# A change to a kernel

A Trainium2 kernel in raw Bass. Each change is traced through the code before it is run; then its result is given, and at the end why.

## The inputs

From the reference program:

~~~python
kernel_name = 'mk_vit_tower_d1_tok_img768_r4_592249'
~~~

The reference program's inputs, by name, type and shape:

~~~text
x: float32 [8, 3, 64, 64]
L0_tok_W0: float32 [64, 48]
L0_tok_b0: float32 [64]
L0_tok_W1: float32 [64, 192]
L0_tok_b1: float32 [64]
L0_tok_W2: float32 [64, 768]
L0_tok_b2: float32 [64]
L0_tok_Wf: float32 [192, 192]
L0_tok_bf: float32 [192]
L0_tok_idx0: int32 [4096]
L0_tok_idx1: int32 [1024]
L0_tok_idx2: int32 [256]
L0_attn_W_qkv: float32 [192, 576]
L0_attn_W_out: float32 [192, 192]
L0_attn_b_out: float32 [192]
L0_ffn_norm_scale: float32 [192]
L0_ffn_gate_w: float32 [16, 192]
L0_ffn_gate_b: float32 [16]
L0_ffn_mlp1_w: float32 [16, 768, 192]
L0_ffn_mlp1_b: float32 [16, 768]
L0_ffn_mlp2_w: float32 [16, 192, 384]
L0_ffn_mlp2_b: float32 [16, 192]
~~~

## The kernel

This version passes the check below. Parts that the changes do not touch are left out, as marked.

~~~python
import numpy as np
import concourse.bass as bass
from concourse import mybir
from contextlib import ExitStack
F32 = mybir.dt.float32
F16 = mybir.dt.float16
I32 = mybir.dt.int32
U32 = mybir.dt.uint32
ALU = mybir.AluOpType
ACT = mybir.ActivationFunctionType
AX = mybir.AxisListType
P = 128
NB, NTOK, D = 8, 256, 192
NT = NB * NTOK // P
ROWS = NB * NTOK
D1 = D - P
EMB, GP, CH = 64, 16, 3
# ... lines 18 to 22 left out
QW = 2 * P
NE, TOPK, HID = 16, 4, 384
QT = ROWS // P
TILES = ROWS * TOPK // P + NE - 1
STEPS = TILES
RING = 8
AHEAD = 6
TAB = STEPS + 1
ROWC = D1 + 5
# ... lines 32 to 38 stand in the diff
SQ = 2.0 ** 9
LN_EPS, RMS_EPS, ATT_EPS = 1e-5, 1e-5, 1e-6
LIMIT, ALPHA = 7.0, 1.702
SIGMAX = float(1.0 / (1.0 + np.exp(-np.float64(LIMIT * ALPHA))))
MAGIC = 1597463007.0
def build(nc, x0, x1, x2, idx, w0t, w1t, w2t, wft, bcol, wqk, wo, gw, gb, m1a, m1c, m2, sraw,
          c32, c16, p1, p2, out):
    with ExitStack() as ctx:
        def sb(name, shape, dt=F32):
            return ctx.enter_context(nc.sbuf_tensor(name, shape, dt))
        def sem(name):
            return ctx.enter_context(nc.semaphore(name))
        t_dram = nc.dram_tensor("t_dram", [ROWS + P, ROWT // 2], F32, kind="Internal").ap()
        acc_odd = nc.dram_tensor("acc_odd", [ROWS + P, D], F32, kind="Internal").ap()
        W1s = sb("W1s", [P, NE, 4, 2 * HID], F16)
        W2s = sb("W2s", [P, NE, 2, HC * D], F16)
        C32 = sb("C32", [P, 128 + ND0 + 16 + 2 + NT + NE + 1])
        C16 = sb("C16", [P, 128 * 3 + 256 + ND0 + 2 * NE + P], F16)
        srow_raw = sb("srow_raw", [P, 4])
        srow = sb("srow", [P, 3])
        ident, bmask = C32[:, 0:128], C32[:, 128:128 + ND0]
        c0 = 128 + ND0
        iota16, pcol, pcol_pad, idv = (C32[:, c0:c0 + NE], C32[:, c0 + 16:c0 + 17], C32[:, c0 + 17:c0 + 18],
                                       C32[:, c0 + 18:c0 + 18 + NT])
        emask, jcol = C32[:, c0 + 18 + NT:c0 + 18 + NT + NE], C32[:, c0 + 18 + NT + NE:c0 + 19 + NT + NE]
# ... lines 64 to 66 left out
        bcol16 = C16[0:ROWC, 640 + ND0 + 2 * NE:640 + ND0 + 2 * NE + P]
        idx_sb = sb("idx_sb", [P, 42], I32)
        WF0 = sb("WF0", [P, D])
        WF1 = sb("WF1", [D1 + 1, D])
        BC = sb("BC", [P, 2])
        WA = sb("WA", [P, 2 * (QW + 2 * D) + 2 * D])
        WQK = WA[:, 0:2 * (QW + 2 * D)].rearrange("p (k n) -> p k n", k=2)
        WO = WA[:, 2 * (QW + 2 * D):2 * (QW + 2 * D) + 2 * D].rearrange("p (k n) -> p k n", k=2)
        WQK16 = sb("WQK16", [P, 4, QW + 2 * D], F16)
        GW = sb("GW", [P, 2, NE])
        GS = sb("GS", [P, 2, NE])
        GS16 = sb("GS16", [P, 4, NE], F16)
        GB = sb("GB", [P, NE])
        lz = sb("lz", [P, 208])
        h_all = sb("h_all", [P, NT, D])
        RW = 11136
        R = sb("R", [P, RW])
        mark = [0]
        def carve(shape, dt=F32, parts=P):
            n = 1
            for k in shape:
                n *= k
            words = n if dt != F16 else n // 2
            a = mark[0]
            mark[0] += words
            assert mark[0] <= RW, mark[0]
            v = R[0:parts, a:a + words]
            if dt != F32:
                v = v.bitcast(dt)
            if len(shape) == 1:
                return v
# ... lines 98 to 114 stand in the diff
        o1 = carve([4, 64])
        o2 = carve([64])
        W0T = carve([64], parts=48)
        W1T = carve([2, 64], parts=96)
# ... lines 119 to 143 stand in the diff
        tpT = carve([2, 3, 256], F16)
        g_all = carve([NT, NE])
        Boh = WA[:, 0:1024].bitcast(F16).rearrange("p (n c) -> p n c", n=8)
        oh = WA[:, 1024:1280].rearrange("p (s t k e) -> p s t k e", s=2, t=2, k=TOPK)
        Aoh = carve([8, P], F16)
        mx8, ix8 = carve([2, 8]), carve([2, 8], U32)
        ixf, ew, es = carve([2, TOPK]), carve([2, 2, TOPK]), carve([2])
        ohw, combs = carve([2, TOPK, NE]), carve([2, 2, NE])
# ... lines 152 to 158 stand in the diff
        Ct, Cb = carve([2, 3, P], F16), carve([2, P], F16, parts=67)
        sg, lin, uu, av = (carve([2, HID]) for _ in range(4))
        ah, al = carve([2, HID], F16), carve([2, HID], F16)
        yv = carve([4, D])
        Li = sb("Li", [P, TAB], I32)
        tab = sb("tab", [1, P], I32)
        Grw = carve([RING * ROWT // 2])
        Gr = Grw.bitcast(F16).rearrange("p (s n) -> p s n", s=RING)
        Gr32 = Grw.rearrange("p (s n) -> p s n", s=RING)
        pairs = [ctx.enter_context(nc.psum_tensor(f"pair{k}", [P, 2, 512], F32)) for k in range(4)]
        bank = [pairs[(k + 1) // 2 % 4][:, (k + 1) % 2, :] for k in range(8)]
# ... lines 170 to 184 stand in the diff
        s_hn = sem("s_hn"); s_hh = sem("s_hn_high"); s_hr = sem("s_hn_rows"); s_hnt = sem("s_hn_transposed"); s_hnte = sem("s_hnT_copied")
        s_kv = sem("s_kv"); s_q = sem("s_q"); s_ke = sem("s_k_parts"); s_qe = sem("s_q_parts")
        s_phk = sem("s_phi_k"); s_phq = sem("s_phi_q")
        s_stt = sem("s_state"); s_kvm = sem("s_state_masked"); s_nd = sem("s_num_den"); s_atr = sem("s_att_rows"); s_att_t = sem("s_att_transposed")
        s_att = sem("s_attT_copied"); s_o = sem("s_attention_out"); s_h2 = sem("s_h2")
        s_tp = sem("s_tp"); s_th = sem("s_high_rows"); s_tpt = sem("s_tp_transposed"); s_tpte = sem("s_tpT_copied")
        s_ga = sem("s_gate"); s_row = sem("s_rows_ready"); s_rowd = [sem(f"s_rows_stored{k}") for k in range(2)]
        s_z = sem("s_zero_rows"); s_zd = sem("s_zeros_stored")
        s_mv = sem("s_second_statistics"); s_rr = sem("s_second_roots"); s_po = sem("s_gpsimd_chain")
        s_gs = sem("s_gate_weights_scaled"); s_gc = sem("s_gates_copied"); s_ah = sem("s_attention_weights_high"); s_al = sem("s_attention_weights_low")
        s_nx = sem("s_top_negated"); s_ex = sem("s_top_exp"); s_cb = sem("s_comb_ready"); s_cbd = [sem(f"s_comb_stored{k}") for k in range(2)]
        s_mr = sem("s_members"); s_ma = sem("s_members_summed"); s_rp = sem("s_rank"); s_ru = sem("s_rank_used"); s_sl = sem("s_slots")
        s_oha = sem("s_onehot_tile"); s_ohs = sem("s_onehot_scaled"); s_ohb = sem("s_onehot_row"); s_ohu = sem("s_onehot_used")
        s_sel = sem("s_selection"); s_la = sem("s_list_added"); s_li = sem("s_list_selected")
        s_base = sem("s_base"); s_based = sem("s_base_stored")
        s_tabt = sem("s_table_columns"); s_tabp = sem("s_table_row"); s_tab = sem("s_table_ready")
        s_gr = [sem(f"s_tile_gathered{k}") for k in range(RING)]
        s_tr = sem("s_tile_transposed"); s_tc = sem("s_tile_copied"); s_l1 = sem("s_hidden"); s_sg = sem("s_sigmoid")
        s_lin = sem("s_linear_clipped"); s_u = sem("s_gated"); s_a = sem("s_a"); s_at = sem("s_a_transposed"); s_ahi = sem("s_a_high"); s_alo = sem("s_a_low")
        s_l2 = sem("s_y"); s_y = sem("s_y_weighted"); s_sc = [sem(f"s_scattered{k}") for k in range(2)]
        s_fin = sem("s_final")
        block = ctx.enter_context(nc.Block())
        def wait(eng, s, v):
            if v > 0:
                eng.wait_ge(s, v)
        NCONST = 3 * 16
        @block.sync
        def _(sp):
            sp.dma_start(idx_sb[:, :], idx).then_inc(s_idx, 16)
# ... lines 214 to 248 stand in the diff
                if b < NB:
                    sp.wait_ge(s_row, b + 1)
                    sp.dma_start(tv[:, 2 * b:2 * b + 2, 0:D], rows32[:, b % 2, :, :]).then_inc(s_rowd[b % 2], 16)
                    sp.wait_ge(s_base, b + 1)
                    sp.dma_start(ov[:, 2 * b:2 * b + 2, :], h_all[:, 2 * b:2 * b + 2, :]).then_inc(s_based, 16)
                if b >= 1:
                    c = b - 1
                    sp.wait_ge(s_cb, c + 1)
                    sp.dma_start(tv[:, 2 * c:2 * c + 2, D:D + NE], combs[:, c % 2, :, :]).then_inc(s_cbd[c % 2], 16)
        def roots(eng, b, then):
# ... lines 259 to 263 left out
            then(eng.tensor_scalar(vv[:, p, 0, :], var, LN_EPS, None, ALU.add))
            then(eng.tensor_scalar(s0[:, 0:2], vv[:, p, 0, :], RMS_EPS, None, ALU.mult))
            then(eng.tensor_tensor(vv[:, p, 1, :], s0[:, 0:2], var, ALU.add))
            then(eng.tensor_scalar(y.bitcast(I32), v.bitcast(I32), -0.5, MAGIC, ALU.mult, ALU.add))
            for _ in range(3):
                then(eng.tensor_tensor(s0, y, y, ALU.mult))
                then(eng.tensor_tensor(s1, s0, v, ALU.mult))
                then(eng.tensor_scalar(s2, s1, -0.5, 1.5, ALU.mult, ALU.add))
# ... lines 272 to 274 left out
            eng.tensor_scalar(s2[:, 0:2], rr[:, p, 0, :], 1.0, None, ALU.add).then_inc(s_rr, 1)
        def onehot_row(eng, b):
            eng.wait_ge(s_sl, b + 1)
            wait(eng, s_ohu, b)
# ... lines 279 to 282 left out
        def _(po):
            po.memset(lz[:, :], 0.0).then_inc(s_z, 1)
            po.wait_ge(s_z, 1)
            po.memset(CT1[D1:D1 + 1, :], 1.0).then_inc(s_ms, 1)
            po.wait_ge(s_ms, 1)
            po.wait_ge(s_idx, 16)
            def take(dst, src, col, s):
                po.indirect_dma_start(out=dst, out_offset=None, in_=src,
                                      in_offset=bass.IndirectOffsetOnAxis(ap=idx_sb[:, col:col + 1], axis=0)).then_inc(s, 16)
# ... lines 292 to 299 left out
            po.wait_ge(s_he, NB)
            po.memset(vx[:, :, :, :], 1.0).then_inc(s_ms, 1)
            po.wait_ge(s_ms, 2)
            po.memset(attT[D1:D1 + 1, 1, :], 1.0).then_inc(s_ms, 1)
            po.wait_ge(s_ms, 3)
            po.memset(Mall[:, 0, :], 0.0).then_inc(s_ma, 1)
            def members(b):
                po.wait_ge(s_mr, b + 1)
                po.wait_ge(s_ma, 2 * b + 1)
                po.tensor_tensor(Mall[:, b + 1, :], Mall[:, b, :], Mx[:, 2 * b, :], ALU.add).then_inc(s_ma, 1)
                po.wait_ge(s_ma, 2 * b + 2)
                po.tensor_tensor(Mall[:, b + 1, :], Mall[:, b + 1, :], Mx[:, 2 * b + 1, :], ALU.add).then_inc(s_ma, 1)
# ... lines 312 to 316 left out
            for s in range(1, NB + 1):
                b = s - 1
                po.wait_ge(s_mv, b + 1)
                wait(po, s_row, b - 1)
                wait(po, s_base, b - 1)
# ... lines 322 to 332 left out
            po.wait_ge(s_zd, 16 * (NT + 3))
            def gather(t):
                po.indirect_dma_start(out=Gr32[:, t % RING, :], out_offset=None, in_=t_dram,
                                      in_offset=bass.IndirectOffsetOnAxis(ap=Li[:, t:t + 1], axis=0)).then_inc(s_gr[t % RING], 16)
            for t in range(AHEAD):
                gather(t)
                if t == 0:
                    po.memset(Cb[D1:67, :, :], 1.0).then_inc(s_ms, 1)
            po.wait_ge(s_based, 16 * NB)
            for t in range(STEPS):
                po.wait_ge(s_y, t + 1)
                wait(po, s_sc[t % 2], 16 * (t // 2))
                po.indirect_dma_start(out=(out, acc_odd)[t % 2],
                                      out_offset=bass.IndirectOffsetOnAxis(ap=Li[:, t:t + 1], axis=0),
                                      in_=yv[:, t % 4, :], in_offset=None, compute_op=ALU.add).then_inc(s_sc[t % 2], 16)
# ... lines 348 to 351 left out
            po.dma_start(out[0:ROWS, :], acc_odd[0:ROWS, :], accum_op=ALU.add, max_dma_last_dim=4096).then_inc(s_fin, 16)
            po.wait_ge(s_fin, 16)
        chain = {}
        def link(eng, ins):
            chain["n"] = chain.get("n", 0) + 1
            ins.then_inc(s_dv, 1)
            eng.wait_ge(s_dv, chain["n"])
        @block.vector
        def _(ve):
# ... lines 361 to 428 stand in the diff
            ve.wait_ge(s_ah, 1)
            ve.scalar_tensor_tensor(out=WQK16[:, 1, :], in0=WQK[:, 0, :], scalar=SQ, in1=WQK16[:, 0, :],
                                    op0=ALU.mult, op1=ALU.subtract)
            ve.scalar_tensor_tensor(out=WQK16[0:D1, 3, :], in0=WQK[0:D1, 1, :], scalar=SQ, in1=WQK16[0:D1, 2, :],
                                    op0=ALU.mult, op1=ALU.subtract)
            ve.scalar_tensor_tensor(out=GS16[:, 1, :], in0=GS[:, 0, :], scalar=SQ, in1=GS16[:, 0, :],
# ... lines 435 to 440 stand in the diff
                    link(ve, ve.tensor_tensor(s0, y, y, ALU.mult))
# ... lines 442 to 456 stand in the diff
                for j in range(2):
                    t = 2 * b + j
                    ins = ve.tensor_scalar(hn[:, j, :], h_all[:, t, :], mv[:, t, 0:1], rs1[:, t:t + 1],
                                           ALU.subtract, ALU.mult)
                ins.then_inc(s_hn, 1)
            def low_normal(b):
                p = b % 2
                ve.wait_ge(s_hh, b + 1)
                ve.tensor_tensor(hr[:, p, :, D:D + D1], hn[:, :, P:D], hr[:, p, :, P:D], ALU.subtract)
                ve.tensor_tensor(hr[:, p, :, D + D1:2 * D], hn[:, :, 0:P], hr[:, p, :, 0:P], ALU.subtract).then_inc(s_hr, 1)
            def phi_k(b):
                p = b % 2
                ve.wait_ge(s_ke, b + 1)
                wait(ve, s_stt, b - 1)
                ve.scalar_tensor_tensor(out=phk[:, p, :, :], in0=ek, scalar=1.0, in1=rk,
                                        op0=ALU.min, op1=ALU.add).then_inc(s_phk, 1)
            def phi_q(b):
                p = b % 2
                ve.wait_ge(s_qe, b + 1)
                wait(ve, s_nd, b)
                ve.scalar_tensor_tensor(out=phq.rearrange("p k n -> p (k n)"), in0=eq, scalar=1.0, in1=rq,
                                        op0=ALU.min, op1=ALU.add).then_inc(s_phq, 1)
            def mask_state(b):
                p = b % 2
                ve.wait_ge(s_stt, b + 1)
                wait(ve, s_nd, b)
                ve.tensor_tensor(kvm[:, 0:ND0], bank[4][:, 0:ND0], bmask, ALU.mult)
                ve.tensor_tensor(kvm[0:D1, ND0:NDW], bank[4][0:D1, ND0:NDW], bmask[0:D1, 0:NDW - ND0],
                                 ALU.mult).then_inc(s_kvm, 1)
            def divide(b):
# ... lines 487 to 490 left out
                link(ve, ve.tensor_scalar(z, nd[:, :, HD], ATT_EPS, None, ALU.add))
                link(ve, ve.reciprocal(z, z))
                wait(ve, s_att_t, b)
# ... lines 494 to 507 left out
            def second_norm(b):
                p = b % 2
                ve.wait_ge(s_rr, b + 1)
                wait(ve, s_th, b)
# ... lines 512 to 515 left out
            def low_rows(b):
# ... lines 517 to 519 left out
                ve.tensor_tensor(r2[:, :, D + D1:2 * D], tp[:, :, 0:P], r2[:, :, 0:P], ALU.subtract).then_inc(s_row, 1)
            def gates(b):
                ve.wait_ge(s_ga, b + 1)
                ve.scalar_tensor_tensor(out=g_all[:, 2 * b:2 * b + 2, :],
                                        in0=bank[7][:, 384:416].rearrange("p (t e) -> p t e", t=2), scalar=1.0 / SQ,
                                        in1=GB[:, :].rearrange("p (t e) -> p t e", t=1).broadcast_to([P, 2, NE]),
                                        op0=ALU.mult, op1=ALU.add).then_inc(s_gc, 1)
            full = [P, 2, TOPK, NE]
            def choose(b):
# ... lines 529 to 541 left out
                with nc.allow_low_precision(reason="sums of zeros and one one are exact"):
                    ve.tensor_reduce(Mx[:, 2 * b:2 * b + 2, :], oh[:, p].rearrange("p t k e -> p t e k"), AX.X,
                                     ALU.add).then_inc(s_mr, 1)
            def weights(b):
                p = b % 2
                ve.wait_ge(s_ex, b + 1)
                link(ve, ve.tensor_reduce(es[:, :], ew[:, p, :, :], AX.X, ALU.add))
                link(ve, ve.reciprocal(es[:, :], es[:, :]))
                link(ve, ve.scalar_tensor_tensor(out=ew[:, p, :, :], in0=ew[:, p, :, :], scalar=1.0 / (SA * S2),
                                                 in1=es[:, :].rearrange("p (t k) -> p t k", k=1).broadcast_to([P, 2, TOPK]),
                                                 op0=ALU.mult, op1=ALU.mult))
                link(ve, ve.tensor_tensor(ohw[:, :, :, :], oh[:, p],
                                          ew[:, p, :, :].rearrange("p t (k e) -> p t k e", e=1).broadcast_to(full), ALU.mult))
                wait(ve, s_cbd[p], 16 * (b // 2))
                ve.tensor_reduce(combs[:, p, :, :], ohw[:, :, :, :].rearrange("p t k e -> p t e k"), AX.X,
                                 ALU.add).then_inc(s_cb, 1)
                ve.wait_ge(s_cb, b + 1)
            def add_list(b):
# ... lines 560 to 563 left out
                elif b < NB - 1:
                    ve.wait_ge(s_la, b)
                    ve.tensor_tensor(Lsum, Lsum, part, ALU.add).then_inc(s_la, 1)
                else:
                    ve.wait_ge(s_la, b)
                    ve.tensor_tensor(LiT, Lsum, part, ALU.add).then_inc(s_la, 1)
            def slots(b):
# ... lines 571 to 575 left out
                with nc.allow_low_precision(reason="whole numbers below 32768"):
                    link(ve, ve.tensor_reduce(sl_i[:, 0, :].rearrange("p (t k) -> p t k", t=2), ohw[:, :, :, :], AX.X, ALU.add))
                ve.tensor_single_scalar(sl_i[:, 1, :], sl_i[:, 0, :], 8, ALU.logical_shift_right)
                link(ve, ve.tensor_single_scalar(sl_i[:, 2, :], sl_i[:, 0, :], 255, ALU.bitwise_and))
                wait(ve, s_ohb, b)
                ve.tensor_copy(slf, sl_i[:, 2, :])
                ve.tensor_copy(sl[:, :, :], sl_i[:, 1:3, :]).then_inc(s_sl, 1)
            def onehot_tile(b):
                ve.wait_ge(s_sl, b + 1)
                if b >= 1:
                    add_list(b - 1)
# ... lines 587 to 596 stand in the diff
                if s + 2 < NB:
                    normalise(s + 2)
                mask_state(s)
                if s + 2 < NB:
                    low_normal(s + 2)
                if s >= 1:
                    second_statistics(s - 1)
                divide(s)
# ... lines 605 to 636 left out
            wait(ve, s_ohu, NB - 1)
# ... lines 638 to 653 left out
            link(ve, ve.tensor_scalar(tt_e[:, 3:4], tt_e[:, 2:3], 1.0, None, ALU.add))
# ... lines 655 to 661 left out
            link(ve, ve.tensor_scalar(lpad, bank[3][:, 0:TAB], 0.0, pcol_pad, ALU.is_equal, ALU.mult))
            ve.scalar_tensor_tensor(out=Li[:, :], in0=bank[3][:, 0:TAB], scalar=-1.0, in1=lpad,
                                    op0=ALU.add, op1=ALU.add).then_inc(s_tab, 1)
            def gated(t):
                p = t % 2
                ve.wait_ge(s_l1, t + 1)
                ve.tensor_scalar(lin[:, p, :], bank[2 + 2 * p][:, 0:HID], (LIMIT + 1) * S1, (1 - LIMIT) * S1,
# ... lines 669 to 671 left out
                ve.scalar_tensor_tensor(out=uu[:, p, :], in0=bank[1 + 2 * p][:, 0:HID], scalar=LIMIT * S1,
# ... lines 673 to 678 left out
            def low_half(t):
                p = t % 2
                ve.wait_ge(s_ahi, t + 1)
                ve.scalar_tensor_tensor(out=al[:, p, :], in0=bank[6][:, 0:HID], scalar=SA / (S1 * S1),
# ... lines 683 to 686 left out
                if t + 1 >= 0:
                    low_half(t + 1)
                if t + 2 < STEPS:
                    times_sigmoid(t + 2)
        @block.scalar
        def _(ac):
            for dst, src in ((W2T, w2t.rearrange("(h p) e -> p h e", p=96)), (W1T, w1t.rearrange("(h p) e -> p h e", p=96)),
                             (W0T, w0t), (P1, p1), (P2, p2), (BC[:, :], bcol), (WF0[:, :], wft[0:P, :]),
# ... lines 695 to 721 stand in the diff
            def high_normal(b):
                p = b % 2
                ac.wait_ge(s_hn, b + 1)
                wait(ac, s_hnt, b - 1)
                ac.activation(hr[:, p, :, 0:D], hn, ACT.Copy).then_inc(s_hh, 1)
            def copy_hnT(b):
                p = b % 2
                ac.wait_ge(s_hnt, b + 1)
                wait(ac, s_q, b - 1)
                ac.activation(hnT[:, p, :, :].rearrange("p c n -> p (c n)"), hntb, ACT.Copy).then_inc(s_hnte, 1)
            def kv_parts(b):
                p = b % 2
                ac.wait_ge(s_kv, b + 1)
                wait(ac, s_phk, b)
                wait(ac, s_stt, b - 1)
                ac.activation(ek, kvb[:, :, 0:D], ACT.Exp, scale=1.0 / SQ)
                ac.activation(rk, kvb[:, :, 0:D], ACT.Relu, scale=1.0 / SQ)
                for j in range(2):
                    ins = ac.activation(vx[:, p, j, :].rearrange("p (h w) -> p h w", w=HW)[:, :, 0:HD],
                                        kvb[:, j, D:2 * D].rearrange("p (h d) -> p h d", d=HD), ACT.Copy, scale=1.0 / SQ)
                ins.then_inc(s_ke, 1)
            def q_parts(b):
                ac.wait_ge(s_q, b + 1)
                wait(ac, s_phq, b)
                ac.activation(eq, bank[3], ACT.Exp, scale=1.0 / SQ)
                ac.activation(rq, bank[3], ACT.Relu, scale=1.0 / SQ).then_inc(s_qe, 1)
            def copy_attT(b):
                ac.wait_ge(s_att_t, b + 1)
                wait(ac, s_o, b)
                ac.activation(attT[:, 0, :], bank[6][:, 0:256], ACT.Copy)
                ac.activation(attT[0:D1, 1, :], bank[6][0:D1, 256:512], ACT.Copy).then_inc(s_att, 1)
            def high_rows(b):
                p = b % 2
                ac.wait_ge(s_tp, b + 1)
                wait(ac, s_rowd[p], 16 * (b // 2))
                wait(ac, s_tpt, b - 1)
                ac.activation(rows[:, p, :, 0:D], tp, ACT.Copy).then_inc(s_th, 1)
            def copy_tpT(b):
                p = b % 2
                ac.wait_ge(s_tpt, b + 1)
                wait(ac, s_ga, b - 1)
                ac.activation(tpT[:, p, :, :].rearrange("p c n -> p (c n)"), tptb, ACT.Copy).then_inc(s_tpte, 1)
# ... lines 764 to 812 left out
            def copy_tile(t):
# ... lines 814 to 816 left out
                ac.activation(Cb[0:D1, p, :], trs[p][0:D1, 128:256], ACT.Copy).then_inc(s_tc, 1)
            def sigmoid(t):
                p = t % 2
                ac.wait_ge(s_l1, t + 1)
                ac.activation(sg[:, p, :], bank[1 + 2 * p][:, 0:HID], ACT.Sigmoid, scale=ALPHA / S1).then_inc(s_sg, 1)
            def high_half(t):
                p = t % 2
                ac.wait_ge(s_at, t + 1)
                ac.activation(ah[:, p, :], bank[6][:, 0:HID], ACT.Copy, scale=SA / (S1 * S1)).then_inc(s_ahi, 1)
            def weighted(t):
# ... lines 827 to 830 left out
                ac.activation(yv[:, t % 4, :], bank[5][:, 0:D], ACT.Copy,
                              scale=Gr32[:, t % RING, bass.ds(e + D, 1)]).then_inc(s_y, 1)
# ... lines 833 to 842 left out
        def _(pe):
# ... lines 844 to 846 left out
            pe.wait_ge(s_by, 1)
            for k in range(2):
                for j in range(4):
                    ins = pe.transpose(bank[k][0:96, P * j:P * (j + 1)], B2r[:, 4 * k + j, :], ident)
                ins.then_inc(s_x, 1)
            pe.wait_ge(s_xe, 2)
            for h in range(8):
                ins = mm(bank[2][:, 0:64], XT2[:, h, :, :], W2T[:, h, :], start=h == 0, stop=h == 7)
            ins.then_inc(s_x, 1)
            pe.wait_ge(s_by, 2)
            for k in range(2):
                for j in range(4):
                    ins = pe.transpose(bank[k][0:96, P * j:P * (j + 1)], B1r[:, 4 * k + j, :], ident)
                ins.then_inc(s_x, 1)
            pe.wait_ge(s_xe, 5)
            for b in range(4):
                for h in range(2):
                    ins = mm(bank[2][:, 64 * b:64 * (b + 1)], XT1[:, h, 2 * b:2 * b + 2, :], W1T[:, h, :],
# ... lines 865 to 897 stand in the diff
                    mm(o, CT0[:, t], WF0[:, :], start=True, stop=False)
                    ins = mm(o, CT1[:, t], WF1[:, :], start=False, stop=True)
                ins.then_inc(s_h, 1)
            pe.wait_ge(s_aw, 16 * 5)
            pe.wait_ge(s_al, 1)
            pe.wait_ge(s_he, NB)
            pe.wait_ge(s_ms, 3)
            def hn_transposes(b):
                p = b % 2
                pe.wait_ge(s_hr, b + 1)
                wait(pe, s_hnte, b)
# ... lines 909 to 913 left out
            def tp_transposes(b):
                p = b % 2
                pe.wait_ge(s_row, b + 1)
                wait(pe, s_gc, b)
                for j in range(2):
                    for c in range(3):
                        ins = pe.transpose(tptb[:, 256 * c + P * j:256 * c + P * (j + 1)],
                                           rows[:, p, j, P * c:P * (c + 1)], ident16)
                ins.then_inc(s_tpt, 1)
            def kv(b):
                p = b % 2
                pe.wait_ge(s_hnte, b + 1)
                wait(pe, s_ke, b)
                for j in range(2):
                    t = slice(P * j, P * (j + 1))
                    o = kvb[:, j, 0:2 * D]
                    mm(o, hnT[:, p, 0, t], WQK16[:, 0, QW:], start=True, stop=False)
                    mm(o, hnT[:, p, 0, t], WQK16[:, 1, QW:], start=False, stop=False)
                    mm(o, hnT[:, p, 2, t], WQK16[:, 0, QW:], start=False, stop=False)
                    mm(o, hnT[:, p, 1, t], WQK16[:, 2, QW:], start=False, stop=False)
                    ins = mm(o, hnT[0:D1, p, 1, t], WQK16[0:D1, 3, QW:], start=False, stop=True)
                ins.then_inc(s_kv, 1)
            def query(b):
                p = b % 2
                wait(pe, s_qe, b)
# ... lines 939 to 947 left out
            def state(b):
                p = b % 2
                pe.wait_ge(s_phk, b + 1)
                wait(pe, s_kvm, b)
                wait(pe, s_la, b - 4)
# ... lines 953 to 960 left out
            def num_den(b):
# ... lines 962 to 964 left out
                wait(pe, s_atr, b)
# ... lines 966 to 972 left out
            def att_transposes(b):
                p = b % 2
                pe.wait_ge(s_atr, b + 1)
                wait(pe, s_h2, b)
# ... lines 977 to 1004 left out
            def ranks(b):
                pe.wait_ge(s_mr, b + 1)
                pe.wait_ge(s_ma, 2 * b + 1)
                wait(pe, s_ru, b)
# ... lines 1009 to 1022 left out
            def onehots(b):
                pe.wait_ge(s_ohs, b + 1)
                pe.wait_ge(s_ohb, b + 1)
                wait(pe, s_la, b)
# ... lines 1027 to 1079 left out
            pe.wait_ge(s_dup, 16)
            pe.wait_ge(s_tab, 1)
            def tile_transposes(t):
                pe.wait_ge(s_gr[t % RING], 16 * (t // RING + 1))
                wait(pe, s_tc, t - 1)
# ... lines 1085 to 1090 left out
            def hidden(t):
# ... lines 1092 to 1094 left out
                wait(pe, s_u, t - 1)
# ... lines 1096 to 1104 left out
            def hidden_transposes(t):
                pe.wait_ge(s_a, t + 1)
                wait(pe, s_alo, t)
# ... lines 1108 to 1110 left out
            def down(t):
# ... lines 1112 to 1114 left out
                wait(pe, s_y, t)
# ... lines 1116 to 1121 left out
                mm(bank[5][:, 0:D], bcol16, W1s[0:ROWC, e, 3, 0:D], start=False, stop=True).then_inc(s_l2, 1)
# ... lines 1123 to 1134 left out
def kernel(x, L0_tok_W0, L0_tok_b0, L0_tok_W1, L0_tok_b1, L0_tok_W2, L0_tok_b2, L0_tok_Wf, L0_tok_bf,
# ... lines 1136 to 1142 left out
    A = _np.asarray
# ... lines 1144 to 1152 left out
    b0, b1_, b2_ = A(L0_tok_b0), A(L0_tok_b1), A(L0_tok_b2)
# ... lines 1154 to 1162 left out
    b1 = A(L0_ffn_mlp1_b).reshape(NE, HID, 2).transpose(0, 2, 1).reshape(NE, 2 * HID)
    m2 = A(L0_ffn_mlp2_w).reshape(NE, D, HC, P).transpose(0, 3, 2, 1).reshape(NE, P, HC * D)
# ... lines 1165 to 1169 left out
    tail = ns[P:D]
# ... lines 1171 to 1194 left out
    m1c = _np.concatenate([m1[:, P:D], b1[:, None], b1[:, None], pat, b2r, b2r], axis=1)
# ... lines 1196 to 1221 left out
~~~

## The check

Each version is built for the chip and then run in the instruction-level simulator with its race detector on. The run must end, and the outputs must be finite and agree with the reference within bounds. A version can fail by a data race, a semaphore race, a deadlock, NaN or inf, wrong values, a read of memory that it has not written, or a refusal by the build. The simulator fills memory that was never written with NaN and refuses most reads of bytes that still belong to an earlier tile. The race detector takes semaphore waits and drains, with what follows from them, as order. Queue order serves between TensorE's matmuls and transposes, except in the row-tile case below; on another engine it does not order a compute instruction's write after an earlier compute instruction's read, whatever the distance. It also counts as data races, when nothing orders them, two engines on one PSUM bank and 32-partition quadrant, reads included; two matmuls from different row tiles of one tiling mode into one bank and quadrant; and two Pool instructions in which different Q7 cores both read or both write the same 16 partitions, the cores being counted from each operand's start partition. A wait on an engine's compute instruction covers its earlier compute instructions. Most reads of SBUF or PSUM bytes last written under another tensor's name are refused, padding included.

## Change 1, to the kernel above

~~~diff
--- before.py
+++ after.py
@@ -32,7 +32,6 @@
 CAP = 2048
 HC = HID // P
 ROWT = D + D + 2 * NE
-STAGES = 3
 S1 = 2.0 ** 9
 S2 = 2.0 ** 9
 SA = 2.0 ** 9
@@ -98,17 +97,17 @@
             names = "abcde"[:len(shape)]
             return v.rearrange("p (" + " ".join(names) + ") -> p " + " ".join(names),
                                **{names[k]: shape[k] for k in range(len(shape))})
+        G = 2 * HID
         hw = h_all[:, :, :].rearrange("p t n -> p (t n)")
-        G = 2 * HID
-        stA = [hw[:, 0:G], hw[:, G:2 * G], WA[:, 0:G]]
-        stC = [hw[0:ROWC, 2 * G:3 * G], hw[0:ROWC, 3 * G:4 * G], WA[0:ROWC, G:2 * G]]
-        wst = WQK16[:, :, :].rearrange("p k n -> p (k n)").bitcast(F32)
-        stD = [wst[:, 0:HC * D], wst[:, HC * D:2 * HC * D], carve([HC * D])]
+        W1r = W1s[:, :, :, :].rearrange("p e a n -> p e (a n)").bitcast(F32)
+        W2r = W2s[:, :, :, :].rearrange("p e a n -> p e (a n)").bitcast(F32)
         G0w, G1w, G2w = carve([32 * 24]), carve([8 * 96]), carve([2 * 384])
+        raw_d15 = carve([HC * D])
         G0 = G0w.rearrange("p (k j b c) -> p k j b c", k=2, j=16, b=8)
         G1 = G1w.rearrange("p (j b f) -> p j b f", j=8, b=8)
         G2 = G2w.rearrange("p (j b f) -> p j b f", j=2, b=8)
         XT1 = carve([2, 8, 64], parts=96)
+        raw_c15 = R[0:ROWC, mark[0] - 1024:mark[0] - 1024 + G]
         x2w = mark[0]
         XT2 = carve([8, 8, 16], parts=96)
         X0T = R[0:48, x2w:x2w + 1024].rearrange("p (q n) -> p q n", q=2)
@@ -119,25 +118,37 @@
         W2T = carve([8, 64], parts=96)
         P1 = carve([256])
         P2 = carve([512])
+        mark[0] = RW - 2 * ROWS
+        assert mark[0] >= x2w + 1024 + 256 + 64 + 64 + 128 + 512 + 256 + 512
         CT0 = carve([ROWS])
         CT1 = carve([ROWS], parts=D1 + 1)
         B2r = CT0[:, 0:768].rearrange("p (b n) -> p b n", b=8)
         B1r = CT0[:, 768:1536].rearrange("p (b n) -> p b n", b=8)
         B0r = G2w.rearrange("p (k b n) -> p k b n", k=2, b=8)
+        CT0v = CT0.rearrange("p (b k t) -> p b k t", b=8, k=2)
+        def raw(e):
+            if e < NE - 2:
+                return W1r[:, e + 2, 0:G], W1r[0:ROWC, e + 2, G:2 * G], W2r[:, e + 2, :]
+            if e == NE - 2:
+                a = 2 * 2 * D
+                return hw[:, a + 192:a + 192 + G], hw[0:ROWC, a + 192 + G:a + 192 + 2 * G], hw[:, a + 192 + 2 * G:a + 192 + 2 * G + HC * D]
+            return G1w, raw_c15, raw_d15
         mark[0] = 0
-        rows = carve([2, 2, 2 * D], F16)
-        rows32 = R[:, 0:4 * D].rearrange("p (s t n) -> p s t n", s=2, t=2)
         bst, mv, mv2 = carve([NT, 6]), carve([NT, 2]), carve([NT, 2])
         rs1, ve1 = carve([NT]), carve([NT])
         nw = carve([3, NT])
         vv, rr = carve([2, 2, 2]), carve([2, 2, 2])
         nw2 = carve([2, 3, 4])
         hn, hr = carve([2, D]), carve([2, 2, 2 * D], F16)
+        tail = mark[0]
         hnT = carve([2, 3, 256], F16)
         ek, rk, phk = carve([2, D]), carve([2, D]), carve([2, 2, D])
         vx = carve([2, 2, NDW])
         eq, rq, phq = carve([2 * 256]), carve([2 * 256]), carve([2, 256])
         kvm = carve([NDW])
+        assert mark[0] <= RW - 2 * ROWS
+        rows32 = carve([2, 2, D])
+        rows = rows32.rearrange("p s t n -> p (s t n)").bitcast(F16).rearrange("p (s t n) -> p s t n", s=2, t=2)
         att, zz = carve([2, D]), carve([2, 2 * NH])
         attT = carve([2, 256])
         tp = carve([2, D])
@@ -152,7 +163,7 @@
         Mx, Mall = carve([NT, NE], F16), carve([NB, NE], F16)
         sl_i, sl, slf = carve([3, 8], I32), carve([2, 8], F16), carve([8])
         Lsum = carve([2 * P])
-        mark[0] = 6000
+        mark[0] = tail
         cnt_i, cnt, tt_e = carve([NE], I32), carve([5, NE]), carve([4])
         Sel, lpad, LiT = carve([2, TAB], F16), carve([TAB]), carve([2 * P], F16)
         mark[0] = 4 * D
@@ -170,15 +181,16 @@
         kvb = pairs[1]
         hntb = bank[0][:, 0:384].bitcast(F16)
         tptb = bank[7][:, 0:384].bitcast(F16)
-        l1bank = [(bank[5], bank[6]), (bank[7], bank[4])]
+        l1pair = [pairs[3], pairs[2]]
+        l0bank = [bank[2], bank[7]]
         trs = [bank[0][:, 0:256].bitcast(F16), bank[7][:, 0:256].bitcast(F16)]
         s_c = sem("s_consts_loaded"); s_idx = sem("s_idx_loaded"); s_lw = sem("s_level_weights_loaded")
         s_aw = sem("s_attention_weights_loaded")
-        s_st = [sem(f"s_stage_loaded{k}") for k in range(STAGES)]
+        s_raw = [sem(f"s_expert_loaded{e}") for e in range(NE)]
         s_dup = sem("s_high_tails_doubled")
-        s_sr = sem("s_scales_ready"); s_hi = sem("s_high_parts"); s_lo = sem("s_low_parts"); s_ah0 = sem("s_act_hold")
+        s_sr = sem("s_scales_ready"); s_hi = sem("s_high_parts"); s_lo = sem("s_low_parts");
         s_g2 = sem("s_level2_gathered"); s_g1 = sem("s_level1_gathered"); s_g0 = [sem(f"s_level0_gathered{k}") for k in range(2)]
-        s_by = sem("s_by_batch"); s_x = sem("s_level_matmul"); s_xe = sem("s_level_copied")
+        s_by = sem("s_by_batch"); s_x = sem("s_level_matmul"); s_xe = sem("s_level_copied_by_vector"); s_xa = sem("s_level_copied_by_scalar")
         s_ms = sem("s_constants_set")
         s_h = sem("s_h_matmul"); s_he = sem("s_h_copied")
         s_dv = sem("s_vector_chain")
@@ -214,35 +226,31 @@
             sp.dma_start(C32[:, :], c32).then_inc(s_c, 16)
             sp.dma_start(C16[:, :], c16).then_inc(s_c, 16)
             sp.dma_start(srow_raw[:, :], sraw).then_inc(s_c, 16)
-            def load_expert(e, k):
-                sp.dma_start(stA[k], m1a[e, :, :].rearrange("e p n -> (e p) n")).then_inc(s_st[k], 16)
-                sp.dma_start(stC[k][0:D1, :], m1c[e, 0:D1, :].rearrange("e p n -> (e p) n")).then_inc(s_st[k], 16)
-                sp.dma_start(stC[k][D1:ROWC, :], m1c[e, D1:ROWC, :].rearrange("e p n -> (e p) n")).then_inc(s_st[k], 16)
-                sp.dma_start(stD[k], m2[e, :, :].rearrange("e p n -> (e p) n")).then_inc(s_st[k], 16)
-            for k in range(STAGES):
-                load_expert(slice(k, k + 1), k)
-            with sp.Fori(0, NE // STAGES - 1) as i:
-                for k in range(STAGES):
-                    sp.wait_ge(s_hi, i * STAGES + (k + 1))
-                    sp.wait_ge(s_lo, i * STAGES + (k + 1))
-                    load_expert(bass.ds(i * STAGES + (k + STAGES), 1), k)
-            for e in range(NE // STAGES * STAGES, NE):
-                sp.wait_ge(s_hi, e - STAGES + 1)
-                sp.wait_ge(s_lo, e - STAGES + 1)
-                load_expert(slice(e, e + 1), e % STAGES)
-            sp.wait_ge(s_hi, NE)
-            sp.wait_ge(s_lo, NE)
+            def load_expert(e):
+                a, c, d = raw(e)
+                sp.dma_start(a, m1a[e, :, :]).then_inc(s_raw[e], 16)
+                sp.dma_start(c[0:D1, :], m1c[e, 0:D1, :]).then_inc(s_raw[e], 16)
+                sp.dma_start(c[D1:ROWC, :], m1c[e, D1:ROWC, :]).then_inc(s_raw[e], 16)
+                sp.dma_start(d, m2[e, :, :]).then_inc(s_raw[e], 16)
+            for e in range(NE - 3):
+                load_expert(e)
             sp.dma_start(WQK, wqk.rearrange("(k p) n -> p k n", p=P)).then_inc(s_aw, 16)
             sp.dma_start(GW[:, :, :], gw.rearrange("(k p) n -> p k n", p=P)).then_inc(s_aw, 16)
             sp.dma_start(GB[:, :], gb).then_inc(s_aw, 16)
             sp.dma_start(WO[:, 0, :], wo[0:P, :]).then_inc(s_aw, 16)
             sp.dma_start(WO[0:D1 + 1, 1, :], wo[P:D + 1, :]).then_inc(s_aw, 16)
-            sp.dma_start(W1s[D1:P, :, 2, :], W1s[0:D1, :, 2, :]).then_inc(s_dup, 16)
+            load_expert(NE - 3)
+            load_expert(NE - 2)
+            sp.wait_ge(s_by, 2)
+            sp.wait_ge(s_x, 6)
+            load_expert(NE - 1)
             sp.wait_ge(s_z, 1)
             for t in range(NT + 1):
                 sp.dma_start(acc_odd[t * P:(t + 1) * P, :], lz[:, 0:D]).then_inc(s_zd, 16)
             sp.dma_start(out[ROWS:ROWS + P, :], lz[:, 0:D]).then_inc(s_zd, 16)
             sp.dma_start(t_dram[ROWS:ROWS + P, :], lz[:, 0:ROWT // 2]).then_inc(s_zd, 16)
+            sp.wait_ge(s_lo, NE)
+            sp.dma_start(W1s[D1:P, :, 2, :], W1s[0:D1, :, 2, :]).then_inc(s_dup, 16)
             tv = t_dram[0:ROWS, :].rearrange("(t p) n -> p t n", p=P)
             ov = out[0:ROWS, :].rearrange("(t p) n -> p t n", p=P)
             for b in range(NB + 1):
@@ -361,68 +369,55 @@
             ve.wait_ge(s_c, NCONST)
             ve.tensor_scalar(srow[:, :], srow_raw[:, 0:3], S1, None, ALU.mult).then_inc(s_sr, 1)
             ve.wait_ge(s_sr, 1)
-            def low_parts(e, k, n):
-                ve.wait_ge(s_hi, n)
-                ve.scalar_tensor_tensor(out=W1s[:, e, 1, :], in0=stA[k], scalar=srow[:, 0:1],
+            def low(e):
+                a, c, d = raw(e)
+                ve.wait_ge(s_hi, e + 1)
+                ve.scalar_tensor_tensor(out=W1s[:, e, 1, :], in0=a, scalar=srow[:, 0:1],
                                         in1=W1s[:, e, 0, :], op0=ALU.mult, op1=ALU.subtract)
-                ve.scalar_tensor_tensor(out=W1s[0:ROWC, e, 3, :], in0=stC[k], scalar=srow[0:ROWC, 1:2],
+                ve.scalar_tensor_tensor(out=W1s[0:ROWC, e, 3, :], in0=c, scalar=srow[0:ROWC, 1:2],
                                         in1=W1s[0:ROWC, e, 2, :], op0=ALU.mult, op1=ALU.subtract)
-                ve.scalar_tensor_tensor(out=W2s[:, e, 1, :], in0=stD[k], scalar=S2,
+                ve.scalar_tensor_tensor(out=W2s[:, e, 1, :], in0=d, scalar=S2,
                                         in1=W2s[:, e, 0, :], op0=ALU.mult, op1=ALU.subtract).then_inc(s_lo, 1)
-            def low(e):
-                low_parts(slice(e, e + 1), e % STAGES, e + 1)
-            with ve.Fori(0, 2) as i:
-                for k in range(STAGES):
-                    low_parts(bass.ds(i * STAGES + k, 1), k, i * STAGES + (k + 1))
-            ve.wait_ge(s_g2, 32)
-            ve.tensor_copy(B2r.rearrange("p b (j f) -> p j b f", j=2), G2).then_inc(s_by, 1)
-            ve.wait_ge(s_g1, 16 * 8)
-            ve.tensor_copy(B1r.rearrange("p b (j f) -> p j b f", j=8), G1).then_inc(s_by, 1)
-            low(6)
-            for k in range(2):
-                ve.wait_ge(s_x, 1 + k)
-                ve.tensor_copy(XT2[:, :, 4 * k:4 * k + 4, :],
-                               bank[k][0:96, :].rearrange("p (b h g) -> p h b g", b=4, h=8)).then_inc(s_xe, 1)
-            low(7)
-            ve.wait_ge(s_x, 3)
-            ve.tensor_copy(o2, bank[2][:, 0:64]).then_inc(s_xe, 1)
-            for k in range(2):
-                ve.wait_ge(s_x, 4 + k)
-                ve.tensor_copy(XT1[:, :, 4 * k:4 * k + 4, :],
-                               bank[k][0:96, :].rearrange("p (b h g) -> p h b g", b=4, h=2)).then_inc(s_xe, 1)
-            low(8)
-            ve.wait_ge(s_x, 6)
-            ve.tensor_copy(o1, bank[2][:, 0:256].rearrange("p (b e) -> p b e", b=4)).then_inc(s_xe, 1)
-            low(9)
-            for k in range(4):
-                ve.wait_ge(s_x, 7 + k)
-                ve.tensor_scalar(CT1[0:EMB, 512 * k:512 * k + 512], bank[3 + k % 2][0:EMB, :], BC[0:EMB, 1:2], None,
-                                 ALU.add).then_inc(s_xe, 1)
-            low(10)
-            for k in range(4):
-                ve.wait_ge(s_x, 11 + k)
-                for j in range(2):
-                    ins = ve.tensor_scalar(CT0[EMB:P, 512 * k + 256 * j:512 * k + 256 * (j + 1)],
-                                           l1bank[k % 2][j][EMB:P, 0:256], BC[EMB:P, 0:1], None, ALU.add)
-                ins.then_inc(s_xe, 1)
-            CT0v = CT0.rearrange("p (b k t) -> p b k t", b=8, k=2)
-            n = 14
-            for k in range(2):
+            def copy_split(dst, k, n, h):
+                ve.wait_ge(s_x, n)
+                ve.tensor_copy(dst[:, :, 4 * k:4 * k + 4, :],
+                               bank[k][0:96, :].rearrange("p (b h g) -> p h b g", b=4, h=h)).then_inc(s_xe, 1)
+            def by_batch0(k):
                 ve.wait_ge(s_by, 1)
                 ve.wait_ge(s_g0[k], 16 * 16)
                 ve.tensor_copy(B0r[:, k].rearrange("p b (j c) -> p j b c", j=16), G0[:, k]).then_inc(s_by, 1)
-                for q in range(2):
-                    if k == 0 or q == 0:
-                        low(11 + 2 * k + q)
-                    ve.wait_ge(s_x, n + 1)
-                    ve.tensor_copy(X0T[:, q, :], bank[q][0:48, :]).then_inc(s_xe, 1)
-                    if k == 1:
-                        low(14 + q)
-                    ve.wait_ge(s_x, n + 2)
-                    ve.tensor_scalar(CT0v[0:EMB, 4 * q:4 * q + 4, k, :],
-                                     bank[2 + q][0:EMB, :].rearrange("p (b t) -> p b t", b=4), BC[0:EMB, 0:1], None,
-                                     ALU.add).then_inc(s_xe, 1)
-                    n += 2
+            def copy_x0(k):
+                ve.wait_ge(s_x, 15 + 4 * k)
+                ve.tensor_copy(X0T[:, 0, :], bank[0][0:48, :]).then_inc(s_xe, 1)
+            def copy_level0(k):
+                ve.wait_ge(s_x, 16 + 4 * k)
+                ve.tensor_scalar(CT0v[0:EMB, 0:4, k, :], l0bank[0][0:EMB, :].rearrange("p (b t) -> p b t", b=4),
+                                 BC[0:EMB, 0:1], None, ALU.add).then_inc(s_xe, 1)
+            ve.wait_ge(s_g2, 32)
+            ve.tensor_copy(B2r.rearrange("p b (j f) -> p j b f", j=2), G2).then_inc(s_by, 1)
+            low(0)
+            copy_split(XT2, 0, 1, 8)
+            copy_split(XT2, 1, 2, 8)
+            low(1)
+            ve.wait_ge(s_x, 3)
+            ve.tensor_copy(o2, bank[2][:, 0:64]).then_inc(s_xe, 1)
+            low(2)
+            ve.wait_ge(s_g1, 16 * 8)
+            ve.tensor_copy(B1r.rearrange("p b (j f) -> p j b f", j=8), G1).then_inc(s_by, 1)
+            low(3)
+            copy_split(XT1, 0, 4, 2)
+            copy_split(XT1, 1, 5, 2)
+            low(4)
+            ve.wait_ge(s_x, 6)
+            ve.tensor_copy(o1, bank[2][:, 0:256].rearrange("p (b e) -> p b e", b=4)).then_inc(s_xe, 1)
+            for e in range(5, 10):
+                low(e)
+            by_batch0(0)
+            low(10)
+            copy_x0(0)
+            low(11)
+            copy_level0(0)
+            low(12)
             ve.wait_ge(s_aw, 16 * 5)
             ve.tensor_scalar(GS[:, 0, :], GW[:, 0, :], srow_raw[:, 0:1], None, ALU.mult)
             ve.tensor_scalar(GS[:, 1, :], GW[:, 1, :], srow_raw[:, 3:4], None, ALU.mult).then_inc(s_gs, 1)
@@ -435,6 +430,13 @@
                                     op0=ALU.mult, op1=ALU.subtract)
             ve.scalar_tensor_tensor(out=GS16[0:D1, 3, :], in0=GS[0:D1, 1, :], scalar=SQ, in1=GS16[0:D1, 2, :],
                                     op0=ALU.mult, op1=ALU.subtract).then_inc(s_al, 1)
+            low(13)
+            by_batch0(1)
+            low(14)
+            copy_x0(1)
+            copy_level0(1)
+            low(15)
+            ve.wait_ge(s_lo, NE)
             def rsqrt(y, v, s0, s1, s2):
                 link(ve, ve.tensor_scalar(y.bitcast(I32), v.bitcast(I32), -0.5, MAGIC, ALU.mult, ALU.add))
                 for _ in range(3):
@@ -442,15 +444,17 @@
                     link(ve, ve.tensor_tensor(s1, s0, v, ALU.mult))
                     link(ve, ve.tensor_scalar(s2, s1, -0.5, 1.5, ALU.mult, ALU.add))
                     link(ve, ve.tensor_tensor(y, y, s2, ALU.mult))
-            for t in range(NT):
-                ve.wait_ge(s_he, t // 2 + 1)
-                ins = ve.bn_stats(bst[:, t, :], h_all[:, t, :])
-            link(ve, ins)
-            for t in range(NT):
-                ins = ve.bn_aggr(mv[:, t, :], bst[:, t, :])
-            link(ve, ins)
-            link(ve, ve.tensor_scalar(ve1, mv[:, :, 1], LN_EPS, None, ALU.add))
-            rsqrt(rs1, ve1, nw[:, 0, :], nw[:, 1, :], nw[:, 2, :])
+            def first_statistics(b0, b1):
+                t0, t1 = 2 * b0, 2 * b1
+                for t in range(t0, t1):
+                    ve.wait_ge(s_he, t // 2 + 1)
+                    ins = ve.bn_stats(bst[:, t, :], h_all[:, t, :])
+                link(ve, ins)
+                for t in range(t0, t1):
+                    ins = ve.bn_aggr(mv[:, t, :], bst[:, t, :])
+                link(ve, ins)
+                link(ve, ve.tensor_scalar(ve1[:, t0:t1], mv[:, t0:t1, 1], LN_EPS, None, ALU.add))
+                rsqrt(rs1[:, t0:t1], ve1[:, t0:t1], nw[:, 0, t0:t1], nw[:, 1, t0:t1], nw[:, 2, t0:t1])
             def normalise(b):
                 p = b % 2
                 wait(ve, s_hr, b)
@@ -587,10 +591,12 @@
                 ve.tensor_tensor(Aoh[:, :, :], iota256[:, 0:P].rearrange("p (n c) -> p n c", n=1).broadcast_to([P, 8, P]),
                                  sl[:, 0, :].rearrange("p (n c) -> p n c", c=1).broadcast_to([P, 8, P]),
                                  ALU.is_equal).then_inc(s_oha, 1)
+            first_statistics(0, 2)
             normalise(0)
             low_normal(0)
             normalise(1)
             low_normal(1)
+            first_statistics(2, NB)
             phi_k(0)
             phi_q(0)
             for s in range(NB):
@@ -695,27 +701,59 @@
                              (WF1[:, :], wft[P:D + 1, :])):
                 ac.dma_start(dst, src).then_inc(s_lw, 16)
             ac.wait_ge(s_sr, 1)
-            def high_parts(e, k):
-                ac.activation(W1s[:, e, 0, :], stA[k], ACT.Copy, scale=srow[:, 0:1])
-                ac.activation(W1s[0:ROWC, e, 2, :], stC[k], ACT.Copy, scale=srow[0:ROWC, 2:3])
-                ac.activation(W2s[:, e, 0, :], stD[k], ACT.Copy, scale=S2).then_inc(s_hi, 1)
-            with ac.Fori(0, NE // STAGES) as i:
-                for k in range(STAGES):
-                    ac.wait_ge(s_st[k], i * 64 + 64)
-                    ac.sem_inc(s_ah0, 1)
-                    high_parts(bass.ds(i * STAGES + k, 1), k)
-            for e in range(NE // STAGES * STAGES, NE):
-                ac.wait_ge(s_st[e % STAGES], 64 * (e // STAGES + 1))
-                high_parts(slice(e, e + 1), e % STAGES)
-            ac.wait_ge(s_lo, NE)
+            def high(e):
+                a, c, d = raw(e)
+                ac.wait_ge(s_raw[e], 64)
+                wait(ac, s_lo, e - 1)
+                ac.activation(W1s[:, e, 0, :], a, ACT.Copy, scale=srow[:, 0:1])
+                ac.activation(W1s[0:ROWC, e, 2, :], c, ACT.Copy, scale=srow[0:ROWC, 2:3])
+                ac.activation(W2s[:, e, 0, :], d, ACT.Copy, scale=S2).then_inc(s_hi, 1)
+            def copy_level2(k):
+                ac.wait_ge(s_x, 7 + k)
+                ac.activation(CT1[0:EMB, 512 * k:512 * k + 512], bank[3 + k % 2][0:EMB, :], ACT.Identity,
+                              bias=BC[0:EMB, 1:2]).then_inc(s_xa, 1)
+            def copy_level1(k):
+                ac.wait_ge(s_x, 11 + k)
+                ac.activation(CT0[EMB:P, 512 * k:512 * k + 512].rearrange("p (j n) -> p j n", j=2),
+                              l1pair[k % 2][EMB:P, :, 0:256], ACT.Identity, bias=BC[EMB:P, 0:1]).then_inc(s_xa, 1)
+            def copy_x0(k):
+                ac.wait_ge(s_x, 17 + 4 * k)
+                ac.activation(X0T[:, 1, :], bank[1][0:48, :], ACT.Copy).then_inc(s_xa, 1)
+            def copy_level0(k):
+                ac.wait_ge(s_x, 18 + 4 * k)
+                ac.activation(CT0v[0:EMB, 4:8, k, :], l0bank[1][0:EMB, :].rearrange("p (b t) -> p b t", b=4),
+                              ACT.Identity, bias=BC[0:EMB, 0:1]).then_inc(s_xa, 1)
+            for e in range(4):
+                high(e)
+            for k in range(4):
+                high(4 + k)
+                copy_level2(k)
+            high(8)
+            copy_level1(0)
+            copy_level1(1)
+            high(9)
+            copy_level1(2)
+            copy_level1(3)
+            high(10)
+            high(11)
+            copy_x0(0)
+            high(12)
+            copy_level0(0)
             ac.wait_ge(s_aw, 16 * 5)
             ac.activation(WQK16[:, 0, :], WQK[:, 0, :], ACT.Copy, scale=SQ)
             ac.activation(WQK16[:, 2, :], WQK[:, 1, :], ACT.Copy, scale=SQ)
             ac.wait_ge(s_gs, 1)
             ac.activation(GS16[:, 0, :], GS[:, 0, :], ACT.Copy, scale=SQ)
             ac.activation(GS16[:, 2, :], GS[:, 1, :], ACT.Copy, scale=SQ).then_inc(s_ah, 1)
+            high(13)
+            high(14)
+            high(15)
+            copy_x0(1)
+            copy_level0(1)
             for b in range(NB):
                 ac.wait_ge(s_h, b + 1)
+                if b == 2:
+                    ac.wait_ge(s_lo, NE - 1)
                 ac.activation(h_all[:, 2 * b:2 * b + 2, :], bank[4 + b % 4][:, 0:2 * D].rearrange("p (t n) -> p t n", t=2),
                               ACT.Copy).then_inc(s_he, 1)
             ac.wait_ge(s_ms, 3)
@@ -865,33 +903,33 @@
                              start=h == 0, stop=h == 1)
             ins.then_inc(s_x, 1)
             for k in range(4):
-                if k >= 2:
-                    pe.wait_ge(s_xe, 7 + k - 2)
+                wait(pe, s_xa, k - 1)
                 g = slice(32 * k, 32 * k + 32)
                 mm(bank[3 + k % 2][0:EMB, :], o2[g, :], P2[g, :], start=True, stop=True).then_inc(s_x, 1)
-            pe.wait_ge(s_xe, 10)
+            pe.wait_ge(s_xe, 6)
             for k in range(4):
-                if k >= 2:
-                    pe.wait_ge(s_xe, 11 + k - 2)
+                pe.wait_ge(s_xa, 4 + max(k - 1, 0))
                 for j in range(2):
                     g = slice(64 * j, 64 * j + 64)
-                    ins = mm(l1bank[k % 2][j][EMB:P, 0:256], o1[g, k, :], P1[g, :], start=True, stop=True)
+                    ins = mm(l1pair[k % 2][EMB:P, j, 0:256], o1[g, k, :], P1[g, :], start=True, stop=True)
                 ins.then_inc(s_x, 1)
-            n = 14
-            pe.wait_ge(s_xe, 10)
             for k in range(2):
                 pe.wait_ge(s_by, 3 + k)
                 for q in range(2):
-                    pe.wait_ge(s_xe, n - 3 if k else 10)
                     for j in range(4):
                         ins = pe.transpose(bank[q][0:48, P * j:P * (j + 1)], B0r[:, k, 4 * q + j, :], ident)
                     ins.then_inc(s_x, 1)
-                    pe.wait_ge(s_xe, n + 1)
-                    mm(bank[2 + q][0:EMB, :], W0T, X0T[:, q, :], start=True, stop=True).then_inc(s_x, 1)
-                    n += 2
-            pe.wait_ge(s_xe, 22)
+                    if q == 0:
+                        pe.wait_ge(s_xe, 7 + 2 * k)
+                    else:
+                        pe.wait_ge(s_xa, 9 + 2 * k)
+                    mm(l0bank[q][0:EMB, :], W0T, X0T[:, q, :], start=True, stop=True).then_inc(s_x, 1)
+            pe.wait_ge(s_xe, 10)
+            pe.wait_ge(s_xa, 8)
             for b in range(NB):
                 wait(pe, s_he, b - 3)
+                if b == 3:
+                    pe.wait_ge(s_xa, 12)
                 for j in range(2):
                     t = slice(P * (2 * b + j), P * (2 * b + j + 1))
                     o = bank[4 + b % 4][:, D * j:D * (j + 1)]
~~~

### Trace

1. Hunks in order.
   - `STAGES` is removed.
   - `raw(e)` views appear: W1s/W2s slot e+2 for e<14, h_all for 14, G1w/raw_c15/raw_d15 for 15. CT0 and CT1 move to RW-4096.
   - In the attention carve, rows moves behind kvm; the table scratch moves from 6000 to `tail`.
   - l1pair, l0bank, s_raw[16] and s_xa are new; s_st and s_ah0 go.
   - Sync loads lose most waits, and the s_dup copy moves.
   - Vector gets a new order of low parts and level copies, and split first statistics.
   - Scalar gets high parts plus half of the level copies.
   - TensorE waits on s_xe and s_xa.

2. Raw slots. One W1s expert is 4*768 fp16 = 1536 fp32 words = 2G, and W2s is 1152 fp16 = 576 words, so the views fit exactly. Can `high(e)` destroy raw(e-2)? `wait(ac, s_lo, e - 1)` means low(0..e-2) ended. For e=2 it waits 1; for e=7, 6; for e=15, 14, which is low(13), the reader of slot 15. low(e) waits s_hi e+1, which carries high(e-2) too. Slots 0 and 1 hold no raw data. Names match, since the views are of W1s and W2s.

3. Raw 14: start 768+192=960, end 960+1536+576=3072=16*192, in bounds. The h copy of batch 2 covers 768..1152. `if b == 2: ac.wait_ge(s_lo, NE - 1)` waits 15, so low(14) and, through its s_hi wait, high(14) have ended. Batches 0 and 1 stop at 768.

4. Raw 15: G1w is 768..1536; raw_d15 is 2304..2880; XT1 is 2880..3904 and raw_c15 takes 2880..3648. The load waits s_by 2 (G1 copied to B1r) and s_x 6 (XT1 matmuls ended). Both old readers are covered.

5. First layout end: 3904+1024+256+64+64+128+512+256+512=6720, below 7040; CT0 7040..9088, CT1 ..11136=RW. The assert holds.

6. Attention layout: hr ends at 1432 = tail, hnT 2200, phk 3736. NDW is in left-out lines; twelve heads of 17 give 204: kvm then ends near 6292, rows near 7060. The assert has about 750 words to spare.

7. Does `bst` at 0..96 overwrite G0 under a same-engine read? Queue order would not be enough on Vector. `ve.wait_ge(s_lo, NE)` after low(15) covers by_batch0(1). B0r's write over G2w is covered by `ve.wait_ge(s_by, 1)`. hr over G1w is written by Scalar after s_hn, past low(15) and high(15).

8. Table scratch at 1432..1820 lies in hnT. LiT and the counts are written after phi_q of the last batch, whose s_qe follows s_q and whose phi_k follows s_kv, so hnT's readers are finished. Later sg (1280..2048) overlays the scratch; its first write follows s_l1, and TensorE waits s_tab first. The table code is partly left out.

9. Rows at about 6292..7060 meet the ring Grw (768+384+128+3072+768+768=5888, to 7552). The gather reads t_dram, into which the rows DMA writes, so it must follow s_rowd; those waits sit in left-out lines. TensorE's reads of rows precede the gates and thus Li.

10. Counts. s_xe: XT2 1,2; o2 3; XT1 4,5; o1 6; x0(0) 7; level0(0) 8; x0(1) 9; level0(1) 10. s_xa: level2 1..4; level1 5..8; x0(0) 9; level0(0) 10; x0(1) 11; level0(1) 12. s_x: 1..6, 7..10, 11..14, then 15..18 and 19..22. TensorE's `7 + 2 * k` gives 7, 9, and `9 + 2 * k` gives 9, 11, all matching.

11. Level 2: banks 3,4. k=2 waits s_xa 1 and k=3 waits 2, so different row tiles never meet in a bank. Level 1: pairs[3] is banks 5,6 and pairs[2] is banks 3,4; k=0,1 wait 4, k=2 waits 5, k=3 waits 6. The j=0 and j=1 row tiles use different banks. Does the Scalar read of `l1pair[...][EMB:P, :, 0:256]` over two banks stand? The Trainium skill's advanced details state that one instruction may read several PSUM banks.

12. Level 0: banks 2 and 7. Bank 2 is free after s_xe 6. At k=1 the wait for 9 covers level0(0)=8, and 11 covers 10. Bank 0 and 1 transposes of k=1 follow waits 7 and 9. X0T half 0 is rewritten after s_x 19, past matmul 16; half 1 after 21, past 18. X0T over XT2 follows s_x 3.

13. H matmuls: s_xe 10 and s_xa 8 free banks 4..6 and finish batches 0..3 of CT0; `b == 3` waits s_xa 12 before bank 7 and before batches 4..7. For b=4, s_he 1 frees bank 4. kvb (banks 1,2) comes after that.

14. BC on Scalar: nothing on Scalar waits s_lw. Its first BC use waits s_x 7, which follows TensorE matmuls that need W2T. TensorE's s_lw wait is in left-out lines 844-846; Vector's BC read at the same s_x count relied on the same route. BC[EMB:P] starts at partition 64, like its input. B1r under CT0[EMB:P] was read before s_x 5, and Scalar waits 11.

15. Can the engines deadlock? Scalar's copy_level2(0) needs s_x 7, hence s_xe 5, after low(3), which needs only high(3). copy_level1(0) needs s_xe 6 after low(4). copy_x0(0) needs s_x 17, hence s_xe 7, issued before low(11); low(10) needs high(10), already ahead. high(12) needs s_lo 11, from low(10). s_gs follows low(12), after high(12). high(15) needs low(13), which follows s_ah. copy_x0(1) on Scalar needs s_xe 9, before low(15). The last raw load needs only early events. No cycle appears.

16. Statistics: batches 0,1 finish by links before normalise; first_statistics(2, NB) uses disjoint columns and finishes before normalise(2). low_normal(0) needs Scalar after all h copies, none of which needs Vector beyond s_lo 15.

17. The s_dup copy waits s_lo NE, which includes every high part and every low read of row 2. The attention loads target WA, which no raw slot now uses. s_raw[e] gets 4*16=64 and is awaited in full.

18. Every printed hazard closes. The riskiest new access is raw data held in the destination weights, closed by `wait(ac, s_lo, e - 1)`; next is rows inside the gather ring, resting on left-out waits. The version is expected to pass.

Verdict before the run: it passes the check (chance of passing: 86 in 100).

### Result

The version passed the check. It also gave the right result on a Trainium2 chip.

## Why change 1 passed

A near version failed with a data race:

~~~text
RaceCondition: Single-core race (core 0)
WRITE(W1s) without proper synchronization with prior op READ(W1s) which is DVE instruction #63, but this WRITE is only synchronized with DVE instructions through #60. The current op is SDMA packets on HWDGE queue of SP (qSPDynamicHW) engines 0,1,2,3,4,5,6,7,8,9,10,11,12,13,14,15 (#92 on engine 0).
[cut]
~~~

From that version to this one:

~~~diff
--- before.py
+++ after.py
@@ -250,5 +250,5 @@
             sp.dma_start(out[ROWS:ROWS + P, :], lz[:, 0:D]).then_inc(s_zd, 16)
             sp.dma_start(t_dram[ROWS:ROWS + P, :], lz[:, 0:ROWT // 2]).then_inc(s_zd, 16)
-            sp.wait_ge(s_hi, NE)
+            sp.wait_ge(s_lo, NE)
             sp.dma_start(W1s[D1:P, :, 2, :], W1s[0:D1, :, 2, :]).then_inc(s_dup, 16)
             tv = t_dram[0:ROWS, :].rearrange("(t p) n -> p t n", p=P)
~~~

The easiest place to break is the final copy, `sp.dma_start(W1s[D1:P, :, 2, :], W1s[0:D1, :, 2, :])`. It writes partitions 64 to 127 of row 2 for every expert. `low(e)` reads `W1s[0:ROWC, e, 2, :]`, partitions 0 to 68, so the two meet on partitions 64 to 68. `sp.wait_ge(s_lo, NE)` holds the copy until `low(15)` has ended, and each `low(e)` waits `s_hi` at e+1, so every high part is covered too.

The near version waited only `s_hi` at 16. `high(15)` waits `s_lo` at 14, which is `low(13)`. Counting the printed Vector compute instructions from `srow` as 1, `low(13)` is 58 to 60, `by_batch0(1)` is 61 and `low(14)` is 62 to 64. The message's limit of #60 is thus the end of `low(13)`. Its #63 is the second instruction of `low(14)`, whose `in1` is `W1s[0:ROWC, 14, 2, :]`. Nothing ordered that read, or the matching read in `low(15)`, before the DMA write.

The deciding rule comes from the check and the message: before a DMA overwrites bytes that another engine reads, semaphore waits or drains, with what follows from them, must cover the last reader. A wait on the producer's count reaches, of another engine's readers, only those that the producer's own waits cover. The near version's effect on a chip is not run.

The trace in hindsight. The forecast was right. Step 17 decided it: the copy "waits s_lo NE, which includes every high part and every low read of row 2". It did not name the shared partitions 64 to 68.

Step 16 is false in "none of which needs Vector beyond s_lo 15". The h copies need `s_h`, whose matmuls wait `s_xe` at 10. `copy_level0(1)` makes that tenth increment after `low(14)` has made the fifteenth of `s_lo`. No cycle follows, because that increment comes before `first_statistics`.

Steps 6, 8, 9 and 14 lean on left-out lines, for the size `NDW`, the table code, the `s_rowd` waits and the `s_lw` wait. The pass settles these for the simulator, and the chip run gave right values.

To carry over. When a DMA overwrites rows that a second engine still reads after a first engine made them, check that its wait counts the reader's semaphore to the last trip. With the producer's final count, work out how many reader trips that producer itself waited for.
